# A change to a kernel

A Trainium2 kernel in raw Bass. Each change is traced through the code before it is run; then its result is given, and at the end why.

## The inputs

From the reference program:

~~~python
kernel_name = 'mk_adaln_attn_ffn_d2_seqx_r8_f1a274'
~~~

The reference program's inputs, by name, type and shape:

~~~text
x: float32 [4, 256, 256]
fside_BxSxS_0: float32 [4, 256, 256]
cond_512: float32 [4, 64]
L0_cond_w: float32 [256]
L0_cond_u: float32 [256]
L0_attn_Wq: float32 [256, 256]
L0_attn_Wk: float32 [256, 256]
L0_attn_Wv: float32 [256, 256]
L0_attn_Wo: float32 [256, 256]
L0_cond2_w: float32 [256]
L0_cond2_u: float32 [256]
L0_ffn_w1: float32 [1024, 256]
L0_ffn_g1: float32 [256]
L0_ffn_w2: float32 [1024, 256]
L0_ffn_g2: float32 [256]
L0_ffn_w3: float32 [256, 1024]
L0_ffn_g3: float32 [1024]
L1_cond_w: float32 [256]
L1_cond_u: float32 [256]
L1_attn_in_proj_w: float32 [1344, 256]
L1_attn_conv_w: float32 [768, 4]
L1_attn_conv_b: float32 [768]
L1_attn_dt_bias: float32 [64]
L1_attn_A_log: float32 [64]
L1_attn_D: float32 [64]
L1_attn_norm_w: float32 [512]
L1_attn_out_proj_w: float32 [256, 512]
L1_cond2_w: float32 [256]
L1_cond2_u: float32 [256]
L1_ffn_w_gate: float32 [8, 256]
L1_ffn_w1: float32 [8, 704, 256]
L1_ffn_w2: float32 [8, 256, 704]
L1_ffn_w3: float32 [8, 704, 256]
~~~

## The kernel

This version passes the check below. Parts that the changes do not touch are left out, as marked.

~~~python
import concourse.bass as bass
from concourse import mybir
from contextlib import ExitStack
from math import exp
P = 128
B, T, D = 4, 256, 256
N = B * T
CT = D // P
NT = N // P
HALF = 512
NCH = N // HALF
NH, HD = 16, 16
VW = 2 * HD
G4 = NH // 4
H = 1024
HT = H // P
DIN, NS, SH, SP_ = 512, 128, 64, 8
XT = DIN // P
Q = 32
NC = P // Q
# ... lines 21 to 42 left out
def build(nc, a, arow, ypair, out):
# ... lines 44 to 50 left out
    with ExitStack() as ctx:
        def sb(name, shape, dt=F):
            return ctx.enter_context(nc.sbuf_tensor(name, shape, dt))
        def sem(name):
            return ctx.enter_context(nc.semaphore(name))
        ARENA = 30 * 1024
        arena_at = (nc.sbuf_base + 31) // 32 * 32
        arena = sb("arena", [P, ARENA])
        K = 1024
# ... lines 60 to 62 left out
        xT = sb("xT", [P, CT, N])
        A = sb("A", [P, CT, N])
        R = sb("R", [P, 4, NCH, CT * HALF])
        ident = sb("ident", [P, P])
        identb = sb("identb", [P, P], BF)
        ones = sb("ones", [P, P])
# ... lines 69 to 73 left out
        notfirst = sb("notfirst", [P, T])
        hmask = sb("hmask", [P, 2])
        iota = sb("iota", [P, NE])
        condT = sb("condT", [64, B])
        wu = sb("wu", [P, 4, 2, CT])
# ... lines 79 to 91 left out
        tf = sb("tf", [P, B])
        hf = sb("hf", [P, B])
        cb = sb("cb", [P, B])
        ew = sb("ewx", [P, 4, CT])
        dec, omd, dq, rdq = (sb(n, [P, 4, CT, B]) for n in ("dec", "omd", "dq", "rdq"))
        wabs = sb("wabs", [P, 3])
        wsc = sb("wsc", [P, 3])
        winv = sb("winv", [P, 3])
        wat = sb("wat", [P, 3])
        wtmp = sb("wtmp", [P, 3])
# ... lines 102 to 105 left out
        ss3, msq3, root3, rms3, peak3, den3, oscale3, iscale3 = \
            (sb(n, [P, NT]) for n in ("ss3", "msq3", "root3", "rms3", "peak3", "den3", "oscale3", "iscale3"))
# ... lines 108 to 113 stand in the diff
        dmats = [sb(f"dmat{i}", [P, N]) for i in range(2)]
        wter = arena[:, 27 * K:30 * K].bitcast(BF).rearrange("p (w n) -> p w n", w=3)
        def by_half(o):
            return arena[:, o * K:(o + 2) * K].rearrange("p (c a n) -> p c a n", c=NCH, a=CT)
        qT, kT = [by_half(13), R[:, 0].rearrange("p c (a n) -> p c a n", a=CT)], by_half(15)
        zT = [arena[:, 17 * K + 512 * i:17 * K + 512 * (i + 1)] for i in range(2)]
        vv = arena[:, 18 * K:22 * K].rearrange("p (i h d) -> p i h d", i=NT, h=NH)
# ... lines 121 to 132 left out
        gb = arena[:, 0:H]
        diagg = arena[:, K:K + 2 * CT * P].rearrange("p (a l n) -> p a l n", a=CT, l=2)
        FO = K + 2 * CT * P
        def ffn(k, words=K):
# ... lines 137 to 164 left out
        xdt, hg, hgT = pair(20 * K + 512, 512), pair(21 * K + 512, 512), pair(22 * K + 512, 512)
# ... lines 166 to 182 left out
        rows = inproj[:].rearrange("p a n -> p (a n)")[:, 512:512 + NT * D].rearrange("p (i n) -> p i n", i=NT)
# ... lines 184 to 233 left out
        gid = sb("gid", [P, BLK], U32)
        PS = ctx.enter_context(nc.psum_tensor("PS", [P, 8, HALF], F))
# ... lines 236 to 242 stand in the diff
        ld_y = [sem(f"ld_y{i}") for i in range(4)]
# ... lines 244 to 258 stand in the diff
            def done(ins, name=own):
                count[name] = count.get(name, 0) + 1
                ins.then_inc(S[name], 1)
                eng.wait_ge(S[name], count[name])
# ... lines 263 to 265 left out
        block = ctx.enter_context(nc.Block())
        @block.sync
# ... lines 268 to 281 stand in the diff
            load(wqkv, a["wqkv"], "attn")
            load(wo, a["wo"], "attn")
            load(hmask[:], a["hmask"], "attn")
# ... lines 285 to 291 left out
            sp.wait_ge(S["dve_R"], 8)
            sp.wait_ge(S["act_euk"], 16)
# ... lines 294 to 317 left out
                    .then_inc(st_out, 16)
            sp.wait_ge(st_out, 16 * NT // 2)
# ... lines 320 to 326 stand in the diff
            pool.wait_ge(ld["const"], 6 * 16)
# ... lines 328 to 334 stand in the diff
                pool.tensor_tensor(root[:, t], msq[:, t], half[:].broadcast_to([P, 4]), ALU.pow).then_inc(S["pool_root"], 1)
                done(pool.tensor_tensor(rms1[:, t], msq[:, t], mhalf[:].broadcast_to([P, 4]), ALU.pow))
            def out_scales(c):
                t, four = slice(4 * c, 4 * c + 4), [P, 4, 2]
                pool.wait_ge(S["dve_den"], 8 + c + 1)
                done(pool.tensor_tensor(oscale[:, t, :], den[:, t, :], rms1[:, t].unsqueeze(2).broadcast_to(four), ALU.mult))
                pool.tensor_tensor(oscale[:, t, :], oscale[:, t, :], wat[:, 0:2].unsqueeze(1).broadcast_to(four), ALU.mult)\
                    .then_inc(S["pool_osc"], 1)
            def weighted(i):
# ... lines 344 to 346 left out
                pool.tensor_tensor(z3[i % 4], hh[i % 2], gb, ALU.mult).then_inc(S["pool_z3"], 1)
            def roots3(p):
# ... lines 349 to 351 left out
                pool.tensor_tensor(root3[:, t], msq3[:, t], half[:].broadcast_to([P, 2]), ALU.pow).then_inc(S["pool_root"], 1)
                done(pool.tensor_tensor(rms3[:, t], msq3[:, t], mhalf[:].broadcast_to([P, 2]), ALU.pow))
                done(pool.tensor_scalar(rms3[:, t], rms3[:, t], wat[:, 2:3], None, ALU.mult))
            def out_scales3(p):
                t = slice(2 * p, 2 * p + 2)
                pool.wait_ge(S["dve_scale3"], p + 1)
                pool.tensor_tensor(oscale3[:, t], den3[:, t], rms3[:, t], ALU.mult).then_inc(S["pool_osc"], 1)
# ... lines 359 to 368 left out
            roots3(NT // 2 - 1)
            out_scales3(NT // 2 - 1)
# ... lines 371 to 376 stand in the diff
                pool.wait_ge(S["act_seg"], 4 * i + 2 * half + 2)
                pool.wait_ge(S["dve_tok"], i + 1)
                part = lm[i % 2][:, 32 * half:32 * half + 32, :]
                pool.tensor_tensor(part, part, gm[i % 2].unsqueeze(1).broadcast_to([P, 32, Q]), ALU.mult).then_inc(S["pool_m"], 1)
# ... lines 381 to 387 stand in the diff
            steps(1)
            masked_decay(0, 0)
# ... lines 390 to 412 left out
        @block.scalar
        def _(act):
# ... lines 415 to 430 stand in the diff
                    ct, b = divmod(n, 2)
                    sc.activation(dmats[i % 2][:, n * T:(n + 1) * T], notfirst[:], ACT.Copy,
                                  scale=dec[:, m, ct, 2 * c + b:2 * c + b + 1]).then_inc(S["act_decay"], 1)
# ... lines 434 to 441 stand in the diff
                    act.wait_ge(S["dve_scan"], 2 * i - 1 + w)
                for n in range(4):
# ... lines 444 to 457 stand in the diff
                    act.wait_ge(S["dve_num"], i)
                for ct in range(CT):
                    cols = slice(ct * HALF, (ct + 1) * HALF)
                    sc.activation(sums[0][:, cols], fT[:, c, cols], ACT.Exp, bias=wu[:, m, 1, ct:ct + 1])\
                        .then_inc(S["act_euk"], 1)
            def reciprocal_guess(i):
                db, df = sums[3], sums[2]
                act.wait_ge(S["dve_den"], i + 1)
# ... lines 466 to 495 stand in the diff
                for e in range(2):
                    sc.activation(qT[e][:, c, mt, :], bank(b), ACT.Copy, scale=hmask[:, e:e + 1]).then_inc(S["act_q"], 1)
            def pt_copy(u):
# ... lines 499 to 502 left out
                if u == 4:
                    act.wait_ge(S["dve_tern"], 3)
                n = 512 * (tt + 1)
                sc.activation(pt(u)[:, 0:n], PSB[:, 4 * HALF:4 * HALF + n], ACT.Copy).then_inc(S["act_pt"], 1)
            def turned_sums(p):
                act.wait_ge(S["pe_r"], p + 1)
                sc.activation(rT[:, p % 2, :], PS[:, 6 + p % 2, 256:512], ACT.Copy).then_inc(S["act_rT"], 1)
            def weigh(u):
# ... lines 511 to 515 left out
                for j in range(4):
                    sc.activation(pr[u % 2][:, j, 0:n], PS[:, 2 * (u % 2) + j // 2, (j % 2) * 256:(j % 2) * 256 + n],
                                  ACT.Exp, bias=nmx[:, u % 2, j:j + 1],
                                  accum_out=esum[:, u // 2 % 2, 4 * (u % 2) + j:4 * (u % 2) + j + 1]).then_inc(S["act_exp"], 1)
            def gate_part(n):
# ... lines 521 to 523 left out
                if k == 4 and i < 7:
                    scaled_inputs(i + 1, 1)
                if k == 1:
                    reciprocal_guess(i)
                if k == 2 and i < 7:
                    decay(i + 1)
                if k == 3 and i < 7:
# ... lines 531 to 536 stand in the diff
                    pt_copy(u - 1)
                if u in (9, 10):
# ... lines 539 to 549 left out
            for c in range(2):
                act.wait_ge(S["dve_A"], 3 + c)
                sc.activation(sqf[c], A[:, :, c * HALF:(c + 1) * HALF], ACT.Square).then_inc(S["act_sq"], 1)
            def sigmoid_tiles(g):
                lo, hi = ROUTE[g]
                act.wait_ge(S["dve_x"], X_FFN + hi)
                sc.activation(A[:, :, lo * P:hi * P], xT[:, :, lo * P:hi * P], ACT.Sigmoid).then_inc(S["act_sg"], 1)
            def silu(i):
                act.wait_ge(S["pool_osc"], i // 4 + 1)
                for k in (2 * i, 2 * i + 1):
# ... lines 560 to 562 left out
                    sc.activation(sw[k % 2], bank(2 * (k % 2)), ACT.Silu, scale=oscale[:, i, 0:1]).then_inc(S["act_sw"], 1)
# ... lines 564 to 572 left out
            def out_rows(i):
                act.wait_ge(S["pe_o"], i + 1)
                act.wait_ge(S["pool_osc"], i // 2 + 3)
# ... lines 576 to 593 left out
            act.wait_ge(ld["ssd"], 12 * 16)
            sc.preload_act_table_set(LN_EXP)
            done(sc.activation(anegb[:], alog[:], ACT.Exp), "act_exw")
            for k in range(XT):
                sc.activation(outproj[:, k, :], outproj[:, k, :], ACT.Copy, scale=normw[:, k:k + 1]).then_inc(S["act_opw"], 1)
# ... lines 599 to 602 left out
            sc.activation(soft, soft, ACT.Ln, bias=1.0).then_inc(S["act_sp2"], 1)
            def conv_start(n):
                act.wait_ge(S["pe_xbc"], n + 4 if n < 3 else 2 * n + 2)
                k, b = XBC_ORDER[n], XBC_BANK[n]
                done(sc.activation(xc[:, k, :], PSB[:, b * HALF:(b + 2) * HALF], ACT.Identity,
                                   scale=convw[:, k, 3:4], bias=convb[:, k:k + 1]), "act_cv")
            def decay_exp(n):
                act.wait_ge(S["pe_w"], n + 1)
                b = 1 - n % 2
                if n < NC:
                    m = Q * (n + 1)
                    dst, src = ddt[0:m, n].rearrange("p i h -> p (i h)"), PS[0:m, b, :]
                elif n == NC:
                    dst, src = es.rearrange("p c i h -> p (c i h)"), bank(b)
                else:
                    dst, src = est.rearrange("p c i h -> p (c i h)"), bank(b, 256)
                sc.activation(dst, src, ACT.Exp).then_inc(S["act_w"], 1)
# ... lines 620 to 643 left out
            def state(i, c):
# ... lines 645 to 647 left out
                sc.activation(sst[:, c - 1, :], bank(4 + (c - 1) % 2), ACT.Copy).then_inc(S["act_s"], 1)
            def by_chunk(i):
# ... lines 650 to 652 left out
                for c in range(NC):
                    last = sc.activation(xbd[i % 2][:, :, c, :], xdt[i % 2].rearrange("p (h q) -> p h q", h=SH), ACT.Copy,
                                         scale=cmask[:, c:c + 1])
                last.then_inc(S["act_xbd"], 1)
            def turned(i):
                act.wait_ge(S["pe_t"], i + 1)
# ... lines 659 to 665 stand in the diff
                if i >= 2:
                    act.wait_ge(S["dve_x"], X_FFN + i - 1)
                done(sc.activation(rsb[i % 2], bank(3, P), ACT.Ln, scale=1.0 / DIN, bias=eps5[:]))
                sc.activation(rsb[i % 2], rsb[i % 2], ACT.Exp, scale=-0.5).then_inc(S["act_rs"], 1)
# ... lines 670 to 698 left out
            def token_rows(c):
                act.wait_ge(S["pe_at"], c + 5)
                sc.activation(rows[:, 4 * c:4 * c + 4, :], PSB[:, (4 + 2 * c) * HALF:(6 + 2 * c) * HALF].rearrange("p (i n) -> p i n", i=4),
                              ACT.Copy).then_inc(S["act_atok"], 1)
            def token_x(c):
                act.wait_ge(S["pe_xtok"], c + 1)
                sc.activation(xtok[:, 4 * c:4 * c + 4, :], PSB[:, (4 + 2 * c) * HALF:(6 + 2 * c) * HALF].rearrange("p (i n) -> p i n", i=4),
                              ACT.Copy).then_inc(S["act_xtok"], 1)
# ... lines 707 to 713 left out
            sc.activation(wt[:, 1, :], delta[:], ACT.Sigmoid, scale=-1.0).then_inc(S["act_xtok"], 1)
            act.wait_ge(S["dve_tokv"], 1)
            sc.activation(tokv[:].rearrange("p s i h v b -> p (s i h) v b")[:, :, 1, :], here[:].rearrange("p i (h b) -> p (i h) b", h=2),
                          ACT.Copy, scale=pcol[:]).then_inc(S["act_xtok"], 1)
            sc.preload_act_table(ACT.Silu)
            def turned_block(b):
# ... lines 720 to 722 left out
                sc.activation(xbT[b % 2].rearrange("p k n -> p (k n)"), bank(6, 256), ACT.Copy).then_inc(S["act_xbt"], 1)
            def silu_block(s):
                kind, u, w = STEPS[s][0], 3 * (s % 2), sl[s % 2]
                if s >= 2:
                    if STEPS[s - 2][0] == "whole":
                        act.wait_ge(S["dve_hb"], s - 1)
                    else:
                        act.wait_ge(S["pe_ht"], TURNED[s - 2])
# ... lines 731 to 740 left out
            def result(b):
# ... lines 742 to 744 left out
                sc.activation(yb[b % YB], bank(7, 256), ACT.Copy).then_inc(S["act_y"], 1)
# ... lines 746 to 756 left out
            for i in range(NT):
                if i % 2 == 0:
                    act.wait_ge(ld_y[i // 2], 32)
                sc.activation(yw[:, i, :], y01[:, 1, i, :], ACT.Copy, scale=wt[:, 1, i:i + 1]).then_inc(S["act_yw"], 1)
        @block.vector
# ... lines 762 to 791 stand in the diff
                x, y, name = (ekq, df, "act_ekq") if k == 1 else (ekvq[:], nf, "act_ekvq")
# ... lines 793 to 799 stand in the diff
                    done(v.tensor_tensor_scan(y[:, 0:N - 1][:, ::-1], dmat[:, 1:N][:, ::-1], y[:, 0:N - 1][:, ::-1], y[:, N - 1:N],
                                              ALU.mult, ALU.add), "dve_scan")
                if k == 0:
                    dve.wait_ge(S["act_euk"], CT * (i + 1))
                    done(v.scalar_tensor_tensor(df, g, E30, df, ALU.min, ALU.add), "dve_den")
                if k == 3:
                    done(v.scalar_tensor_tensor(g, g, E30, fc[:, c, :], ALU.min, ALU.mult))
                    done(v.tensor_tensor(nf, nf, g, ALU.add), "dve_num")
                if k == 5:
                    dve.wait_ge(S["act_guess"], i + 1)
                    done(v.scalar_tensor_tensor(df, df, 1e-8, db, ALU.max, ALU.mult))
                    done(v.scalar_tensor_tensor(df, df, 2.0, db, ALU.subtract, ALU.mult))
                if k == 6:
                    done(v.scalar_tensor_tensor(R[:, m, c, :], nf, -1.0, df, ALU.mult, ALU.mult), "dve_R")
            def gate(m, c):
                dve.wait_ge(S["act_sg"], 2 * m + c + 1)
# ... lines 816 to 836 stand in the diff
            gate_step(0, 3)
            gate_step(0, 5)
# ... lines 839 to 845 stand in the diff
                done(v.tensor_scalar(wter[:, w, :], R[:, 1 + w].rearrange("p c n -> p (c n)"), MAGIC, MAGIC,
                                     ALU.add, ALU.subtract), "dve_tern")
            dve.wait_ge(ld["const"], 6 * 16)
# ... lines 849 to 863 left out
            def normalise(p):
                dve.wait_ge(S["act_rT"], p + 1)
                o = 256 * (p % 2)
                done(v.tensor_tensor(zT[p // 2 % 2][:, o:o + 256], PS[:, 6 + p % 2, 0:256], rT[:, p % 2, :], ALU.mult), "dve_zn")
            def maxima(u):
# ... lines 869 to 872 left out
                src = PSB[:, 2 * (u % 2) * HALF:(2 * (u % 2) + 2) * HALF].rearrange("p (j s) -> p j s", j=4)
# ... lines 874 to 907 left out
            dve.wait_ge(S["act_atanh"], 1)
            done(v.tensor_scalar(wat[:], wat[:], 0.5 / 127.0, None, ALU.mult))
            dve.wait_ge(ld["gb"], 32)
# ... lines 911 to 919 left out
            def mean_squares(c):
                dve.wait_ge(S["pe_ss"], c + 1)
                done(v.tensor_scalar(msq[:, 4 * c:4 * c + 4], PS[:, 4 + 3 * c, 0:4], 1.0 / D, 1e-8, ALU.mult, ALU.add), "dve_msq")
            def denominators(c):
                t = slice(4 * c, 4 * c + 4)
                dve.wait_ge(S["pool_root"], c + 1)
# ... lines 926 to 928 left out
            def quantised(c):
                cols = slice(c * HALF, (c + 1) * HALF)
                dve.wait_ge(S["pe_rows"], c + 1)
# ... lines 932 to 961 left out
            def scales3(p):
                t = slice(2 * p, 2 * p + 2)
                dve.wait_ge(S["pool_root"], p + 3)
# ... lines 965 to 976 left out
                done(v.tensor_copy(hqT[i % 2], PS[:, 5 + i % 2, :].bitcast(BF).rearrange("p (k n) -> p k n", k=HT)), "dve_hqt")
            dve.wait_ge(S["pool_osc"], 2)
# ... lines 979 to 994 left out
            dve.wait_ge(ld["ssd"], 12 * 16)
            dve.wait_ge(S["act_exw"], 2)
# ... lines 997 to 1049 left out
            def gated(i):
# ... lines 1051 to 1061 left out
                    done(v.tensor_tensor(h4[:, :, 1:, :], u[:, :, 1:, :], g[:, :, 1:, :], ALU.mult), "dve_hg")
                else:
# ... lines 1064 to 1068 left out
                    done(v.tensor_tensor(h4, vv4, g, ALU.mult), "dve_hg")
            def add_out(i):
                dve.wait_ge(S["act_rs"], i + 1)
                t2 = t1.rearrange("p (a n) -> p a n", a=CT)
                done(v.tensor_tensor(t2, PS[:, 3, 256:512].rearrange("p (a n) -> p a n", a=CT),
                                     rsb[i % 2].unsqueeze(1).broadcast_to([P, CT, P]), ALU.mult))
# ... lines 1075 to 1081 stand in the diff
            for w in (xw[0][96:128, 0, :], xw[1][96:128, 0, :], btok0[0][96:128, :], btok0[1][96:128, :]):
                done(v.memset(w, 0.0))
# ... lines 1084 to 1098 left out
            def gate_tiles(g):
                lo, hi = ROUTE[g]
                dve.wait_ge(S["act_sg"], 7 + g)
                a_ = A[:, :, lo * P:hi * P]
                r_ = R[:, 3, lo // 4].rearrange("p (a n) -> p a n", a=CT)[:, :, lo % 4 * P:((hi - 1) % 4 + 1) * P]
                done(v.tensor_tensor(a_, a_, r_, ALU.mult), "dve_A")
# ... lines 1105 to 1127 left out
            def places(g):
                lo, hi = ROUTE[g]
                h = slice(lo, hi)
                dve.wait_ge(ld["route"], 7 * 16)
# ... lines 1132 to 1225 left out
            def turned_hidden(s):
                kind, u, h = STEPS[s][0], 3 * (s % 2), hb[s % 2]
                dve.wait_ge(S["pe_ht"], TURNED[s])
# ... lines 1229 to 1232 left out
                    done(v.tensor_copy(h[0:64, 640:768], PS[0:64, u + 1, 128:256]), "dve_ht")
# ... lines 1234 to 1236 left out
                    done(v.tensor_copy(h[0:64, 640:640 + UNIT], PS[0:64, u, 5 * UNIT:6 * UNIT]), "dve_ht")
# ... lines 1238 to 1244 left out
            for q in range(4):
# ... lines 1246 to 1248 left out
                dve.wait_ge(S["act_yw"], 2 * q + 2)
# ... lines 1250 to 1252 left out
        def _(pe):
            mm = nc.tensor.matmul
            def acc(dst, pairs, name=None):
                for n, (l, r) in enumerate(pairs):
                    last = mm(dst, l, r, start=(n == 0), stop=(n == len(pairs) - 1))
# ... lines 1258 to 1267 stand in the diff
                acc(bank(b), [(wqkv[:, qk, kt, mt * P:(mt + 1) * P], A[:, kt, ch * HALF:(ch + 1) * HALF]) for kt in range(CT)],
                    "pe_q" if qk == 0 else "pe_k")
            def value(i, dst):
                acc(dst, [(A[:, kt, i * P:(i + 1) * P], wqkv[:, 2, kt, :]) for kt in range(CT)], "pe_v")
            pe.wait_ge(S["dve_A"], 1)
# ... lines 1273 to 1275 left out
            pe.wait_ge(S["act_cond"], 1)
            pe.wait_ge(S["dve_winv"], 1)
            for i in range(4):
                value(i, bank(4 + i, D))
            def second_half(u):
                if u == 9:
                    pe.wait_ge(S["dve_A"], 2)
# ... lines 1283 to 1300 left out
            def scores(u):
# ... lines 1302 to 1309 left out
                ct, ch, t = g // 2, i // 4, (i % 4) * P
# ... lines 1311 to 1333 left out
            def values(u):
# ... lines 1335 to 1350 left out
                if u % 2:
                    pe.wait_ge(S["dve_rinv"], p + 1)
                    for h in range(8):
                        j, o = h % 4, 256 + 128 * (h // 4)
                        last = mm(PS[32 * j:32 * j + 32, 6 + p % 2, o:o + P], rinv[:, p % 2, h:h + 1].broadcast_to([P, VW]), ident[:],
                                  start=True, stop=True)
                    last.then_inc(S["pe_r"], 1)
            def project(i):
                pe.wait_ge(S["dve_zn"], 2 * i + 2)
                for mt in range(CT):
# ... lines 1361 to 1367 stand in the diff
            pe.wait_ge(S["dve_v"], 4)
            for u in range(34):
# ... lines 1370 to 1375 left out
                    values(u - 2)
                if u % 4 == 3 and 7 <= u < 32:
# ... lines 1378 to 1384 stand in the diff
                for i in (2 * p, 2 * p + 1):
                    o = bank(PEAK_BANK[p] + i % 2).rearrange("p (l a n) -> p a l n", l=2, a=CT)
                    for ct in range(CT):
                        last = mm(o[:, ct], A[:, ct, i * P:(i + 1) * P], diagg[:, ct], start=True, stop=True)
                last.then_inc(S["pe_at"], 1)
            def square_sums(c):
                pe.wait_ge(S["act_sq"], c + 1)
                for i in range(4):
                    last = acc(PS[:, 4 + 3 * c, i:i + 1], [(sqf[c][:, ct, i * P:(i + 1) * P], ones[:, 0:1]) for ct in range(CT)])
                last.then_inc(S["pe_ss"], 1)
            def scale_rows(c):
                pe.wait_ge(S["dve_iden"], c + 1)
                pe.wait_ge(S["dve_peak"], c + 2)
# ... lines 1398 to 1401 left out
                last.then_inc(S["pe_rows"], 1)
# ... lines 1403 to 1412 left out
            def turn_hidden(i):
                pe.wait_ge(S["dve_hq"], i + 1)
                if i >= 2:
                    pe.wait_ge(S["dve_hqt"], i - 1)
# ... lines 1417 to 1420 left out
            def down(i):
                pe.wait_ge(S["dve_hqt"], i + 1)
# ... lines 1423 to 1433 left out
            def steps_in(ch):
                pe.wait_ge(ld["ssd"], 12 * 16)
                pe.wait_ge(S["dve_A"], 5 + ch)
# ... lines 1437 to 1451 left out
            pe.wait_ge(S["dve_tern"], 3)
# ... lines 1453 to 1468 left out
            pe.wait_ge(S["dve_A"], 6)
# ... lines 1470 to 1492 left out
            def gate_in(i):
                if i < 2:
                    pe.wait_ge(S["act_w"], NC + 1 + i)
# ... lines 1496 to 1516 left out
                gate_in(i)
            def tokens_x(i):
# ... lines 1519 to 1525 stand in the diff
            def tokens_b(i):
                if 1 <= i <= 2:
# ... lines 1528 to 1534 left out
            def segments(i, j):
# ... lines 1536 to 1540 left out
                for r in range(2):
                    rows, cols = slice(64 * r, 64 * r + 64), [slice(64 * c, 64 * c + 64) for c in range(2)]
# ... lines 1543 to 1546 left out
            def first_states(i):
                pe.wait_ge(S["dve_xw"], i + 1)
                pe.wait_ge(S["dve_tok"], i + 1)
                if i:
                    pe.wait_ge(S["act_s"], SBEF[i - 1] + 3)
                    if i % 2 == 0:
                        pe.wait_ge(S["dve_hg"], i)
# ... lines 1554 to 1560 left out
            def state(i, c):
                pe.wait_ge(S["act_s"], SBEF[i] + c - 2)
                m = Q * c
                acc(bank(4 + (c - 1) % 2), [(btok[i % 2][0:m, :], xw[i % 2][0:m, c - 1, :])], "pe_s")
            def within(i):
# ... lines 1566 to 1572 stand in the diff
                        mm(o[column(l), :, c, :], xc[:, l, chunk_of(i, c)], diag[:, l, :], start=(c == 0), stop=False)
                pe.wait_ge(S["act_xbd"], i + 1)
                pe.wait_ge(S["pool_m"], 2 * i + 2)
                for h in range(16):
                    for l in range(XT):
# ... lines 1578 to 1580 left out
            def between(i):
# ... lines 1582 to 1586 left out
                if i % 2:
                    o = bank(5).rearrange("p (h c q) -> p h c q", h=16, c=NC)
                    for c in range(NC):
                        for l in range(XT):
                            last = acc(o[column(l), :, c, :], [(xc[:, 5, chunk_of(i, c)], sst[:, NC - 1, l * P:(l + 1) * P])])
                last.then_inc(S["pe_yo"], 1)
            def turn(i):
                pe.wait_ge(S["dve_hg"], i + 1)
                pe.wait_ge(S["dve_xw"], min(i + 3, NT))
                for c in range(NC):
# ... lines 1597 to 1603 stand in the diff
                if i == 0:
                    pe.wait_ge(S["act_opw"], XT)
                for mt in range(CT):
                    acc(PS[:, 3, 256 + mt * P:256 + (mt + 1) * P],
                        [(outproj[:, l, mt * P:(mt + 1) * P], hgT[i % 2][:, l * P:(l + 1) * P]) for l in range(XT)])
# ... lines 1609 to 1636 left out
            def logits(g, tiles):
                pe.wait_ge(S["dve_A"], 7 + g)
# ... lines 1639 to 1721 left out
            def up_block(s, part):
                kind = STEPS[s][0]
                if part == 0:
# ... lines 1725 to 1728 left out
                    if s >= 2:
                        if STEPS[s - 2][0] == "whole":
                            pe.wait_ge(S["dve_hb"], s - 1)
                        else:
                            pe.wait_ge(S["dve_ht"], TURNED[s - 2])
# ... lines 1734 to 1739 left out
            def turn_hidden(s):
# ... lines 1741 to 1747 left out
                last.then_inc(S["pe_ht"], 1)
            def down_block(s):
# ... lines 1750 to 1752 left out
                else:
                    pe.wait_ge(S["dve_ht"], TURNED[s])
# ... lines 1755 to 1797 left out
def arrange(x):
    import numpy as np
    f4 = np.float32
# ... lines 1801 to 1804 left out
    def rows(v):
        return np.ascontiguousarray(np.broadcast_to(v, (P,) + v.shape))
# ... lines 1807 to 1835 left out
    both = np.concatenate([w1[..., :full], w3[..., :full], w1[..., full:], w3[..., full:]], 3)
# ... lines 1837 to 1841 left out
    o["within_of"] = rows(np.array([[u // 2 for u in UNIT_OF],
                                    [LASTU - u if u >= LASTU + 1 - NE else NE for u in UNIT_OF]], dtype=f4))
    o["again"] = rows((np.arange(2 * NE) != NE).astype(f4))
    o["iop"] = rows(np.arange(UNIT, dtype=f4))
    o["pcol"] = np.arange(P, dtype=f4).reshape(P, 1)
    o["padrow"] = np.ascontiguousarray(np.arange(BLK * P, dtype=f4).reshape(BLK, P).T)
# ... lines 1848 to 1854 stand in the diff
    o["tri"] = (same & (r[:, None] <= r[None, :])).astype(f4)
    o["cmask"] = ((r[:, None] // Q) == np.arange(NC)[None, :]).astype(f4)
# ... lines 1857 to 1863 stand in the diff
def program(nc, arrays):
# ... lines 1865 to 1880 left out
~~~

## The check

Each version is built for the chip and then run in the instruction-level simulator with its race detector on. The run must end, and the outputs must be finite and agree with the reference within bounds. A version can fail by a data race, a semaphore race, a deadlock, NaN or inf, wrong values, a read of memory that it has not written, or a refusal by the build. The simulator fills memory that was never written with NaN and refuses most reads of bytes that still belong to an earlier tile. The race detector takes semaphore waits and drains, with what follows from them, as order. Queue order serves between TensorE's matmuls and transposes, except in the row-tile case below; on another engine it does not order a compute instruction's write after an earlier compute instruction's read, whatever the distance. It also counts as data races, when nothing orders them, two engines on one PSUM bank and 32-partition quadrant, reads included; two matmuls from different row tiles of one tiling mode into one bank and quadrant; and two Pool instructions in which different Q7 cores both read or both write the same 16 partitions, the cores being counted from each operand's start partition. A wait on an engine's compute instruction covers its earlier compute instructions. Most reads of SBUF or PSUM bytes last written under another tensor's name are refused, padding included.

## Change 1, to the kernel above

~~~diff
--- before.py
+++ after.py
@@ -108,6 +108,7 @@
         def halves(o):
             return arena[:, o * K:(o + 2) * K].rearrange("p (a n) -> p a n", a=CT)
         fT, fc, ek, ekv = halves(0), halves(2), halves(4), halves(6)
+        spent_abs = arena[:, 13 * K:15 * K]
         sums = [arena[:, w:w + K] for w in range(8 * K, 12 * K, K)]
         ekq, ekvq = arena[:, 12 * K:13 * K], sb("ekvq", [P, N])
         tiny = sb("tiny", [P, 2])
@@ -236,7 +237,7 @@
         PSB = PS[:, :, :].rearrange("p b n -> p (b n)")
         def bank(i, n=HALF):
             return PS[:, i, 0:n]
-        ld = {k: sem("ld_" + k) for k in ("x", "f", "const", "small", "ffn", "attn", "ssd", "gb", "route")}
+        ld = {k: sem("ld_" + k) for k in ("x", "f", "f1", "cond", "const", "small", "ffn", "attn", "ssd", "gb", "route")}
         ld_ring = [sem(f"ld_ring{i}") for i in range(RING)]
         ld_xin = [sem(f"ld_xin{i}") for i in range(XR)]
         ld_dn = [sem(f"ld_dn{i}") for i in range(RING)]
@@ -244,15 +245,15 @@
         st_row = sem("st_row")
         st_y = sem("st_y")
         st_out = sem("st_out")
-        NAMES = """dve_self act_self pool_self pe_cond act_cond dve_fmin act_euk dve_fc dve_den act_guess dve_R dve_scan
-            act_wabs act_ek pe_wsum dve_winv act_tanh dve_tern act_exw act_atanh dve_ln act_sg dve_A pe_q pe_k pe_v
+        NAMES = """dve_self act_self pool_self pe_sum dve_ones act_cond dve_fmin act_euk dve_fc dve_den act_guess dve_R dve_scan
+            act_wabs act_ek dve_winv act_tanh dve_tern act_exw act_atanh act_sg dve_A pe_q pe_k pe_v
             act_q dve_k dve_v pe_sc dve_max act_exp pe_pt act_pt pe_z dve_zn pe_wo dve_x pe_at act_atok dve_xq pe_h
             act_sw dve_h act_ss3 pool_z3 dve_scale3 act_y3 dve_hq pe_hqt pe_o act_o pe_ot pe_gate act_gate pe_xbc
             act_cv dve_cv act_xc pe_dt dve_sq act_sp2 dve_dt pe_tok dve_tok pool_stp pe_seg act_seg pool_m pe_yd
             pe_yo dve_hg act_opw pe_op pe_lg dve_mask pe_rank dve_tab pe_xtok act_xtok pe_xbt act_xbt act_si dve_hb
             pe_y act_y dve_tokv pe_ids dve_gid dve_out pe_up pe_w act_w dve_xdt dve_xw pe_s act_s act_xbd pe_t
-            act_hgt act_rs dve_dec act_decay pool_pad dve_rinv pe_r act_rT dve_num act_ekq act_ekvq act_sq act_yw
-            dve_hqt dve_iden dve_msq dve_peak pe_rows pe_ss pool_diag pool_osc pool_root dve_ht pe_ht""".split()
+            act_hgt act_rs dve_dec act_decay dve_rinv pe_r act_rT dve_num act_ekq act_ekvq act_sq act_yw
+            dve_hqt dve_iden dve_msq dve_peak pe_rows pe_ss pool_made pool_osc pool_root dve_ht pe_ht""".split()
         S = {n: sem(n) for n in NAMES}
         def chained(eng, own):
             count = {}
@@ -268,14 +269,12 @@
         def _(sp):
             def load(dst, src, group):
                 sp.dma_start(dst, src).then_inc(ld[group], 16)
-            load(fT, a["fT"], "f")
-            load(wu[:], a["wu"], "small")
-            load(condT[:], a["condT"], "small")
-            load(ones[:], a["ones"], "small")
-            load(notfirst[:], a["notfirst"], "small")
-            load(xT[:], a["xT"], "x")
+            load(condT[:], a["condT"], "cond")
+            load(fT[:, 0, :], a["fT"][:, 0, :], "f")
+            load(fT[:, 1, :], a["fT"][:, 1, :], "f1")
             for w, n in enumerate(("w1T", "w2T", "w3T")):
                 load(R[:, 1 + w].rearrange("p c n -> p (c n)"), a[n], "ffn")
+            load(xT[:], a["xT"], "x")
             for n, m in (("ident", ident), ("negmask", negmaskf), ("ugt", ugt), ("tri", tri),
                          ("step", step), ("iota", iota)):
                 load(m[:], a[n], "const")
@@ -320,7 +319,7 @@
         @block.gpsimd
         def _(pool):
             done = chained(pool, "pool_self")
-            pool.memset(vv[:, :, :, HD:VW], 0.0).then_inc(S["pool_pad"], 1)
+            pool.memset(vv[:, :, :, HD:VW], 0.0).then_inc(S["pool_made"], 1)
             done(pool.memset(half[:], 0.5))
             done(pool.memset(mhalf[:], -0.5))
             pool.wait_ge(ld["gb"], 32)
@@ -328,7 +327,7 @@
             for ct in range(CT):
                 for l in range(2):
                     last = pool.tensor_scalar(diagg[:, ct, l, :], ident[:], gcol[:, ct, l:l + 1], None, ALU.mult)
-            last.then_inc(S["pool_diag"], 1)
+            last.then_inc(S["pool_made"], 1)
             def roots(c):
                 t = slice(4 * c, 4 * c + 4)
                 pool.wait_ge(S["dve_msq"], c + 1)
@@ -371,6 +370,8 @@
             def steps(i):
                 if i >= 2:
                     pool.wait_ge(S["pe_seg"], 2 * (i - 1))
+                if i >= 3:
+                    pool.wait_ge(S["dve_hg"], i - 2)
                 pool.tensor_tensor(stp[i % 2], dAq[:, i].rearrange("p c j n -> p (c j n)").unsqueeze(2).broadcast_to([P, SH, Q]),
                                    step[:].unsqueeze(1).broadcast_to([P, SH, Q]), ALU.mult).then_inc(S["pool_stp"], 1)
             def masked_decay(i, half):
@@ -381,7 +382,7 @@
             pool.wait_ge(ld["ssd"], 12 * 16)
             for k in range(XT):
                 last = pool.tensor_scalar(diag[:, k, :], ident[:], dskip[:, k:k + 1], None, ALU.mult)
-            last.then_inc(S["pool_diag"], 1)
+            last.then_inc(S["pool_made"], 1)
             pool.wait_ge(S["dve_dt"], 3)
             steps(0)
             pool.wait_ge(S["pe_gate"], NT)
@@ -415,16 +416,17 @@
             done = chained(act, "act_self")
             sc = nc.scalar
             LN_EXP = "natural_log_exp_and_others"
-            sc.preload_act_table(ACT.Sigmoid)
-            act.wait_ge(S["pe_cond"], 1)
-            sc.activation(tf[:], bank(7, B), ACT.Sigmoid).then_inc(S["act_cond"], 1)
+            act.dma_start(wu[:], a["wu"]).then_inc(ld["small"], 16)
             sc.preload_act_table_set(LN_EXP)
-            act.wait_ge(ld["small"], 64)
+            act.wait_ge(S["pe_sum"], 1)
+            sc.activation(tf[:], bank(7, B), ACT.Exp, scale=-1.0).then_inc(S["act_cond"], 1)
+            act.wait_ge(ld["small"], 16)
             done(sc.activation(ew[:], wu[:, :, 0, :], ACT.Exp))
             sc.activation(ew[:], ew[:], ACT.Exp, scale=-1.0).then_inc(S["act_exw"], 1)
             def decay(i):
                 m, c = divmod(i, 2)
                 act.wait_ge(S["dve_dec"], 1)
+                act.wait_ge(S["dve_ones"], 1)
                 if i >= 2:
                     act.wait_ge(S["dve_scan"], 2 * (i - 1))
                 for n in range(4):
@@ -434,8 +436,7 @@
             def scaled_inputs(i, w):
                 m, c = divmod(i, 2)
                 src, dst, name = ((ek, ekq, "act_ekq"), (ekv, ekvq, "act_ekvq"))[w]
-                act.wait_ge(S["dve_dec"], 2)
-                act.wait_ge(S["act_ek"], c + 1)
+                act.wait_ge(S["act_ek"], 2 * c + 1)
                 if w:
                     act.wait_ge(S["dve_fc"], min(c, i) + 1)
                 if i:
@@ -444,14 +445,14 @@
                     ct, b = divmod(n, 2)
                     sc.activation(dst[:, n * T:(n + 1) * T], src[:, c, n * T:(n + 1) * T], ACT.Copy,
                                   scale=dq[:, m, ct, 2 * c + b:2 * c + b + 1]).then_inc(S[name], 1)
-            for ct in range(CT):
-                act.wait_ge(S["dve_fmin"], ct + 1)
-                sc.activation(ek[:, ct, :], ek[:, ct, :], ACT.Exp).then_inc(S["act_ek"], 1)
-                if ct == 0:
-                    scaled_inputs(0, 0)
-                decay(ct)
-                if ct == 0:
-                    scaled_inputs(0, 1)
+            def exp_inputs(c):
+                act.wait_ge(S["dve_fmin"], c + 1)
+                sc.activation(ek[:, c, :], ek[:, c, :], ACT.Exp).then_inc(S["act_ek"], 1)
+            def by_condition(c):
+                f4, s4 = (w[:, c, :].rearrange("p (a b t) -> p a b t", a=CT, b=B // NCH) for w in (fc, fT))
+                for b in range(B // NCH):
+                    last = sc.activation(f4[:, :, b, :], s4[:, :, b, :], ACT.Copy, scale=cb[:, 2 * c + b:2 * c + b + 1])
+                last.then_inc(S["act_ek"], 1)
             def bonus(i):
                 m, c = divmod(i, 2)
                 if i:
@@ -466,30 +467,36 @@
                 done(sc.activation(db, df, ACT.Relu, bias=tiny[:, 0:1]))
                 done(sc.activation(db, db, ACT.Ln, bias=tiny[:, 1:2]))
                 sc.activation(db, db, ACT.Exp, scale=-1.0).then_inc(S["act_guess"], 1)
-            bonus(0)
-            scaled_inputs(1, 0)
-            reciprocal_guess(0)
-            act.wait_ge(ld["ffn"], 48)
-            for w in range(3):
-                done(sc.activation(A[:].rearrange("p a n -> p (a n)"), R[:, 1 + w].rearrange("p c n -> p (c n)"), ACT.Abs,
-                                   accum_out=wabs[:, w:w + 1]), "act_wabs")
+            def absolute_sum(w):
+                done(sc.activation(spent_abs, R[:, 1 + w].rearrange("p c n -> p (c n)"), ACT.Abs, accum_out=wabs[:, w:w + 1]), "act_wabs")
             def sigmoid_x(m, c):
                 act.wait_ge(ld["x"], 16)
                 if m:
                     act.wait_ge(S["dve_x"], [0, 4, X_ATT + 4, X_FFN + 4][m] + 4 * c)
                 sc.activation(A[:, :, c * HALF:(c + 1) * HALF], xT[:, :, c * HALF:(c + 1) * HALF], ACT.Sigmoid)\
                     .then_inc(S["act_sg"], 1)
+            decay(0)
+            exp_inputs(0)
+            by_condition(0)
+            act.wait_ge(S["dve_dec"], 2)
+            scaled_inputs(0, 1)
+            bonus(0)
+            exp_inputs(1)
+            by_condition(1)
+            act.wait_ge(ld["ffn"], 48)
+            absolute_sum(0)
+            reciprocal_guess(0)
+            absolute_sum(1)
+            sc.preload_act_table(ACT.Sigmoid)
             sigmoid_x(0, 0)
+            absolute_sum(2)
             sigmoid_x(0, 1)
+            decay(1)
+            scaled_inputs(1, 0)
             act.wait_ge(S["dve_winv"], 1)
             for w in range(3):
                 wv = R[:, 1 + w].rearrange("p c n -> p (c n)")
                 sc.activation(wv, wv, ACT.Tanh, scale=winv[:, w:w + 1]).then_inc(S["act_tanh"], 1)
-            sc.preload_act_table_set(LN_EXP)
-            act.wait_ge(S["dve_ln"], 1)
-            sc.activation(wat[:], wtmp[:], ACT.Ln).then_inc(S["act_atanh"], 1)
-            bonus(1)
-            scaled_inputs(1, 1)
             act.wait_ge(ld["attn"], 48)
             def queries(c, mt, b):
                 act.wait_ge(S["pe_q"], CT * c + mt + 1)
@@ -531,6 +538,11 @@
                     bonus(i + 1)
             for mt in range(CT):
                 queries(0, mt, mt)
+            sc.preload_act_table_set(LN_EXP)
+            act.wait_ge(S["dve_winv"], 2)
+            sc.activation(wat[:], wtmp[:], ACT.Ln).then_inc(S["act_atanh"], 1)
+            bonus(1)
+            scaled_inputs(1, 1)
             for u in range(32):
                 weigh(u)
                 if u:
@@ -659,7 +671,7 @@
                 if i >= 2:
                     act.wait_ge(S["pe_op"], i - 1)
                 src = bank(2).rearrange("p (c l t) -> p l c t", c=NC, l=XT)
-                sc.activation(hgT[i % 2].rearrange("p (l c t) -> p l c t", l=XT, c=NC), src, ACT.Copy)
+                sc.activation(hgT[i % 2].rearrange("p (l c t) -> p l c t", l=XT, c=NC), src, ACT.Copy).then_inc(S["act_hgt"], 1)
                 sc.activation(sqT[i % 2].rearrange("p (l c t) -> p l c t", l=XT, c=NC), src, ACT.Square).then_inc(S["act_hgt"], 1)
             def inverse_root(i):
                 act.wait_ge(S["pe_op"], i + 1)
@@ -762,30 +774,37 @@
         def _(dve):
             done = chained(dve, "dve_self")
             v = nc.vector
-            dve.wait_ge(ld["f"], 16)
-            for ct in range(CT):
-                done(v.tensor_scalar(ek[:, ct, :], fT[:, ct, :], 30.0, None, ALU.min), "dve_fmin")
-            dve.wait_ge(S["act_exw"], 1)
+            done(v.memset(ones[:], 1.0))
+            done(v.memset(notfirst[:], 1.0))
+            done(v.memset(notfirst[:, 0:1], 0.0), "dve_ones")
+            done(v.memset(tiny[:, 0:1], -1e-8))
+            done(v.memset(tiny[:, 1:2], 1e-8))
+            def smallest(c):
+                dve.wait_ge(ld[("f", "f1")[c]], 16)
+                done(v.tensor_scalar(ek[:, c, :], fT[:, c, :], 30.0, None, ALU.min), "dve_fmin")
             dve.wait_ge(S["act_cond"], 1)
+            done(v.tensor_scalar(tf[:], tf[:], 1.0, None, ALU.add))
+            done(v.reciprocal(tf[:], tf[:]))
             done(v.tensor_scalar(hf[:], tf[:], 0.5, 0.5, ALU.mult, ALU.add))
             done(v.tensor_scalar(cb[:], tf[:], 0.2, 0.8, ALU.mult, ALU.add))
+            dve.wait_ge(S["act_exw"], 1)
             done(v.tensor_tensor(dec[:], ew[:].unsqueeze(3).broadcast_to([P, 4, CT, B]),
                                  hf[:].unsqueeze(1).unsqueeze(1).broadcast_to([P, 4, CT, B]), ALU.mult), "dve_dec")
             done(v.tensor_scalar(omd[:], dec[:], -1.0, 1.0, ALU.mult, ALU.add))
             done(v.scalar_tensor_tensor(dq[:], dec[:], 1.0, omd[:], ALU.add, ALU.mult))
             done(v.tensor_scalar(dq[:], dq[:], 1e-12, None, ALU.max), "dve_dec")
+            smallest(0)
             done(v.reciprocal(rdq[:], dq[:]))
-            done(v.memset(tiny[:, 0:1], -1e-8))
-            done(v.memset(tiny[:, 1:2], 1e-8))
-            dve.wait_ge(ld["small"], 64)
-            def tiles(w):
-                return w.rearrange("p (a b t) -> p a b t", a=CT, b=B // NCH)
-            def inputs(c):
-                bs = slice(c * B // NCH, (c + 1) * B // NCH)
-                done(v.tensor_tensor(tiles(fc[:, c, :]), tiles(fT[:, c, :]),
-                                     cb[:, bs].unsqueeze(1).unsqueeze(3).broadcast_to([P, CT, B // NCH, T]), ALU.mult))
-                dve.wait_ge(S["act_ek"], c + 1)
+            smallest(1)
+            def values_in(c):
+                dve.wait_ge(S["act_ek"], 2 * c + 2)
                 done(v.tensor_tensor(ekv[:, c, :], ek[:, c, :], fc[:, c, :], ALU.mult), "dve_fc")
+            def first_input():
+                dve.wait_ge(S["act_ek"], 1)
+                by_batch = [P, CT, B // NCH, T]
+                done(v.tensor_tensor(ekq.rearrange("p (a b t) -> p a b t", a=CT, b=B // NCH),
+                                     ek[:, 0, :].rearrange("p (a b t) -> p a b t", a=CT, b=B // NCH),
+                                     dq[:, 0, :, 0:B // NCH].unsqueeze(3).broadcast_to(by_batch), ALU.mult))
             def gate_step(i, k):
                 m, c = divmod(i, 2)
                 g, nf, df, db = sums
@@ -793,7 +812,10 @@
                 dmat = dmats[i % 2]
                 if k in (1, 2):
                     dve.wait_ge(S["act_decay"], 4 * (i + 1))
-                    dve.wait_ge(S[name], 4 * (i + 1))
+                    if k == 2:
+                        dve.wait_ge(S[name], 4 * (i + 1))
+                    elif i:
+                        dve.wait_ge(S[name], 4 * i)
                     done(v.tensor_tensor_scan(y, dmat[:, 0:N], x, 0.0, ALU.mult, ALU.add))
                     ends = y.rearrange("p (a b t) -> p a b t", a=CT, b=2)[:, :, :, T - 1]
                     done(v.tensor_tensor(ends, ends, rdq[:, m, :, 2 * c:2 * c + 2], ALU.mult))
@@ -816,21 +838,22 @@
                 a_ = A[:, :, c * HALF:(c + 1) * HALF]
                 done(v.tensor_tensor(a_, a_, R[:, m, c, :].rearrange("p (a n) -> p a n", a=CT), ALU.mult), "dve_A")
             def ternary_scales():
-                dve.wait_ge(S["pe_wsum"], 1)
+                dve.wait_ge(S["pe_sum"], 2)
                 done(v.tensor_scalar(wsc[:], bank(6, 3), 1.0 / (D * H), None, ALU.mult))
                 done(v.tensor_scalar(winv[:], wsc[:], 1e-8, None, ALU.add))
                 done(v.reciprocal(winv[:], winv[:]), "dve_winv")
                 done(v.tensor_scalar(wtmp[:], wsc[:], -1.0, 1.0, ALU.mult, ALU.add))
                 done(v.reciprocal(wtmp[:], wtmp[:]))
                 done(v.tensor_scalar(wsc[:], wsc[:], 1.0, None, ALU.add))
-                done(v.tensor_tensor(wtmp[:], wtmp[:], wsc[:], ALU.mult), "dve_ln")
+                done(v.tensor_tensor(wtmp[:], wtmp[:], wsc[:], ALU.mult), "dve_winv")
             def keys(c, mt, b):
                 dve.wait_ge(S["pe_k"], CT * c + mt + 1)
                 done(v.tensor_copy(kT[:, c, mt, :], bank(b)), "dve_k")
             def values(i, src, made):
                 dve.wait_ge(S["pe_v"], made)
                 done(v.tensor_copy(vv[:, i, :, 0:HD], src.rearrange("p (h d) -> p h d", h=NH)), "dve_v")
-            inputs(0)
+            first_input()
+            values_in(0)
             gate_step(0, 1)
             gate_step(0, 0)
             gate_step(0, 2)
@@ -839,7 +862,7 @@
             gate_step(0, 6)
             gate(0, 0)
             ternary_scales()
-            inputs(1)
+            values_in(1)
             gate_step(1, 1)
             def ternary(w):
                 dve.wait_ge(S["act_tanh"], w + 1)
@@ -1075,7 +1098,7 @@
                 sl = xT[:, :, i * P:(i + 1) * P]
                 done(v.tensor_tensor(sl, sl, t2, ALU.add), "dve_x")
             def square_sum(i):
-                dve.wait_ge(S["act_hgt"], i + 1)
+                dve.wait_ge(S["act_hgt"], 2 * i + 2)
                 if i >= 2:
                     dve.wait_ge(S["pe_op"], i - 1)
                 done(v.tensor_reduce(sq1[i % 2], sqT[i % 2].rearrange("p (l n) -> p n l", l=XT), X, ALU.add), "dve_sq")
@@ -1258,10 +1281,11 @@
                 if name:
                     last.then_inc(S[name], 1)
                 return last
-            pe.wait_ge(ld["small"], 64)
-            acc(bank(7, B), [(ones[0:64, :], condT[:, :])], "pe_cond")
+            pe.wait_ge(ld["cond"], 16)
+            pe.wait_ge(S["dve_ones"], 1)
+            acc(bank(7, B), [(ones[0:64, :], condT[:, :])], "pe_sum")
             pe.wait_ge(S["act_wabs"], 3)
-            acc(bank(6, 3), [(ones[:], wabs[:])], "pe_wsum")
+            acc(bank(6, 3), [(ones[:], wabs[:])], "pe_sum")
             pe.wait_ge(ld["attn"], 48)
             pe.wait_ge(ld["const"], 6 * 16)
             def query_or_key(ch, mt, qk, b):
@@ -1361,7 +1385,7 @@
                     last = acc(PS[:, 7, mt * P:(mt + 1) * P],
                                [(wo[:, g, mt * P:(mt + 1) * P], zT[i % 2][:, g * P:(g + 1) * P]) for g in range(4)])
                 last.then_inc(S["pe_wo"], 1)
-            pe.wait_ge(S["pool_pad"], 1)
+            pe.wait_ge(S["pool_made"], 1)
             pe.wait_ge(S["act_q"], 4)
             pe.wait_ge(S["dve_k"], 2)
             scores(0)
@@ -1378,7 +1402,7 @@
                     project((u - 7) // 4)
             project(7)
             def turn_in(p):
-                pe.wait_ge(S["pool_diag"], 1)
+                pe.wait_ge(S["pool_made"], 2)
                 pe.wait_ge(S["dve_A"], 3 + p // 2)
                 if p == 3:
                     pe.wait_ge(S["dve_peak"], 1)
@@ -1519,7 +1543,7 @@
                 if 1 <= i <= 2:
                     pe.wait_ge(S["dve_xw"], i)
                 if i >= 3:
-                    pe.wait_ge(S["act_hgt"], i - 2)
+                    pe.wait_ge(S["act_hgt"], 2 * (i - 2))
                 for k in range(XT):
                     last = nc.tensor.transpose(PS[:, 2, k * P:(k + 1) * P], xc[:, k, i * P:(i + 1) * P], ident[:])
                 last.then_inc(S["pe_tok"], 1)
@@ -1566,7 +1590,7 @@
                 if i:
                     pe.wait_ge(S["dve_hg"], i)
                 else:
-                    pe.wait_ge(S["pool_diag"], 2)
+                    pe.wait_ge(S["pool_made"], 3)
                 o = bank(6).rearrange("p (h c q) -> p h c q", h=16, c=NC)
                 for c in range(NC):
                     for l in range(XT):
@@ -1597,7 +1621,7 @@
                     last = nc.tensor.transpose(PS[:, 2, c * P:(c + 1) * P], hg[i % 2][:, c * P:(c + 1) * P], ident[:])
                 last.then_inc(S["pe_t"], 1)
             def output(i):
-                pe.wait_ge(S["act_hgt"], i + 1)
+                pe.wait_ge(S["act_hgt"], 2 * i + 1)
                 pe.wait_ge(S["dve_tok"], min(i + 3, NT))
                 if i >= NT - 2:
                     pe.wait_ge(S["dve_x"], X_FFN + i)
@@ -1848,7 +1872,6 @@
     o["tcol"] = rows((np.arange(2 * NT) - 2 * NT).astype(f4).reshape(2, NT))
     r = np.arange(P)
     o["ident"] = np.eye(P, dtype=f4)
-    o["ones"] = np.ones((P, P), f4)
     o["negmask"] = np.where(r[None, :] > r[:, None], -3.3e38, 0.0).astype(f4)
     same = (r[:, None] // Q) == (r[None, :] // Q)
     o["ugt"] = (same & (r[:, None] > r[None, :])).astype(f4)
@@ -1857,7 +1880,6 @@
     o["gtf"] = (r[:, None] > r[None, :]).astype(f4)
     o["lef"] = (r[:, None] <= r[None, :]).astype(f4)
     o["step"] = ((r[:, None] % Q) <= np.arange(Q)[None, :]).astype(f4)
-    o["notfirst"] = rows((np.arange(T) > 0).astype(f4))
     o["hmask"] = np.where((r[:, None] // HD % 2) == np.arange(2)[None, :], HD ** -0.5, 0.0).astype(f4)
     o["iota"] = rows(np.arange(NE, dtype=f4))
     return {k: np.ascontiguousarray(v) for k, v in o.items()}
~~~

### Trace

1. The hunks, in order.
   - `spent_abs`: new view, arena words 13K to 15K.
   - Semaphores: `ld` gains `f1`, `cond`. `NAMES` drops `pe_cond`, `pe_wsum`, `dve_ln`, `pool_pad`, `pool_diag` and gains `pe_sum`, `dve_ones`, `pool_made`.
   - Sync: `condT`, two halves of `fT`, the ffn weights, then `xT`; `ones`, `notfirst`, `wu` leave.
   - Pool: pad, `diagg`, `diag` all count `pool_made`; `steps(i)` gains a `dve_hg` wait for i >= 3.
   - Scalar: `wu` DMA, Exp instead of Sigmoid for `tf`, new `exp_inputs`, `by_condition`, `absolute_sum`, new start-up order; Ln, `bonus(1)`, `scaled_inputs(1, 1)` move behind `queries(0, ...)`; `act_hgt` counts twice per tile.
   - Vector: memsets for `ones`, `notfirst`, `tiny`; sigmoid finished by add and reciprocal; `smallest`, `values_in`, `first_input`; `act_ekq` counts shift; `dve_winv` counts 2.
   - Tensor: renamed waits; `tokens_b` waits 2(i-2), `output` waits 2i+1.
   - `arrange`: two host arrays go.

2. Semaphore total: five names out, three in, two load groups in, so zero growth. `spent_abs` is a view, so SBUF does not grow.

3. `spent_abs`. Its size is 2048 words and `R[:, 1 + w]` gives NCH*CT*HALF = 2048. Does it hit live bytes? `ekq` ends at 13K, `ekvq` is separate, and `kT` starts at 15K. `qT[0]` is `by_half(13)`, the same bytes, written by scalar `queries`. Each `absolute_sum` goes through `done(..., "act_wabs")`, which waits for its completion, so the three writes and the later `qT[0]` write are ordered. Locations of `wqkv` and `wo` are left out, but both are needed while `qT[0]` is being filled or used, so they cannot share it. Closed.

4. Constants. DVE writes `ones`, then `notfirst`, then column 0, all through `done`, the last counting `dve_ones` to 1. PE waits `dve_ones` 1 and `ld["cond"]` 16 before `acc(bank(7, B), ...)`. Scalar `decay` waits `dve_ones` 1 before it reads `notfirst`. `tiny` is first read in `reciprocal_guess(0)`, behind `dve_den` 1. No uninitialised read.

5. The sigmoid. ACT waits `pe_sum` 1 and writes exp(-x) to `tf`; DVE waits `act_cond` 1, adds 1 and takes the reciprocal, which is 1/(1+exp(-x)). Every step is chained, so the in-place reads are fresh. The set `natural_log_exp_and_others` holds exp and ln. `bank(7)` is reused by `value(3, bank(7, D))` behind `pe.wait_ge(S["act_cond"], 1)`.

6. `wu` comes on the ACT queue with 16 on `ld["small"]`; ACT waits 16 before `ew`. Printed readers of `wu` are ACT's. The DVE wait `small` 64 went, but `notfirst` and `ones` are now DVE's own work.

7. `fT` halves. `smallest(0)` waits `f`, `smallest(1)` waits `f1`. Does ACT's `by_condition(c)` read `fT[:, c, :]` without a DMA wait? It follows `exp_inputs(c)`, which waited `dve_fmin` c+1, and DVE had waited for that half. `cb` is written before `dec`, and `decay(0)` waited `dve_dec` 1. Shapes: f4[:, :, b, :] is [P, 2, 256], with scale column 2c+b, the batches the old broadcast used.

8. `act_ek` counts: exp(0)=1, condition(0)=2, exp(1)=3, condition(1)=4. `first_input` waits 1, `values_in(0)` 2, `values_in(1)` 4, `scaled_inputs` 2c+1, i.e. 1 or 3. Each count covers what its waiter reads of `ek` and `fc`. `fc[:, c, :]` readers on DVE follow `values_in(c)`; gate_step(0, 3) uses half 0 after count 2.

9. `ekq`. For i=0 DVE writes it: `ek[:, 0, :]` as [P, 2, 2, 256] times `dq[:, 0, :, 0:2]` broadcast to that shape, `done`. Both operands are in SBUF and legal. gate_step(0, 1) has no name wait. For i=1 `scaled_inputs(1, 0)` waits `dve_scan` 1, i.e. the scan of (0, 1), then adds 4; gate_step(1, 1) waits 4*1. For i=7 the total is 28 and the wait is 28. For w=1 the count is still 4(i+1), since `scaled_inputs(0, 1)` stays on ACT. The dropped `dve_dec` 2 wait stands before that call. Consistent.

10. Start-up deadlock, by hand. DVE: memsets, `act_cond` (PE needs only `cond` and `dve_ones`), `act_exw`, `dve_dec` 2, `dve_fmin` 1 and 2, `act_ek` 1 and 2, `dve_fc` 1. ACT: decay(0), exp(0), condition(0), `dve_fc` 1, `ekvq`, `bonus(0)`, so `act_euk` reaches 2 and gate_step(0, 0) goes through. ACT then takes half 1, one absolute sum and `dve_den` 1, giving `act_guess` 1. gate(0, 0) needs `act_sg` 1, given before `absolute_sum(2)`. `ternary_scales` needs `pe_sum` 2, hence `act_wabs` 3, which does not wait on DVE's gate. ACT next gives `act_decay` 8 and `act_ekq` 4 before its `dve_winv` 1 wait, so gate_step(1, 1) proceeds.

11. The moved tail. `bonus(1)` now stands behind `queries(0, 0..1)`, needing `pe_q` 2. PE projects those after `dve_A` 1, from gate(0, 0). Could DVE sit in gate_step(1, 0) waiting for `act_euk` 4 while PE waits for DVE? PE lines 1273 to 1275 are left out; the printed requirements before the queries are `cond`, `dve_ones`, `act_wabs` 3, `attn`, `const` and `dve_A` 1, all met earlier, so the printed lines form no cycle. `wat` reads `wtmp` behind `dve_winv` 2, the last of its chain. `scaled_inputs(1, 1)` needs `dve_scan` 2, already made.

12. Tables: Sigmoid is preloaded after `reciprocal_guess(0)`, then Abs, Copy and Tanh, which the Trainium skill's ScalarE page places with sigmoid or in every set; LN_EXP returns before Ln. Numerically sound.

13. Merged counts. `pool_made`: the pad memset is covered by the chained `done` of `half`, then `diagg` 2, `diag` 3; PE waits 1, 2, 3. One engine, in order. `pe_sum` 2 follows `act_wabs` 3, which comes long after count 1. No ambiguous wait.

14. `act_hgt`. Copy(i) gives 2i+1, Square(i) 2i+2. `output(i)` reads `hgT`, made by Copy, at 2i+1. `square_sum(i)` reads `sqT` at 2i+2. `tokens_b(3)` waits 2, the full tile 0, as before. ScalarE is strict FIFO by the skill's TensorE page, and a wait covers earlier ones. The suspicion: Square(i) may still read bank 2 when PE next writes it with `turn(i+1)`, a bank conflict. `turn` has no `act_hgt` wait.

15. Following that: `inverse_root(i)` reads `bank(3, P)` after `pe_op` i+1, the sum of `sq1`. `square_sum` protects `sq1` reuse with `pe_op` i-1, so PE's read of `sq1` lies before `pe_op`, and `sq1` comes from DVE after `act_hgt` 2i+2. PE's wait on `dve_sq` is in left-out lines 1609 on, but that read needs it. So PE passes Square(i) before it finishes `output(i)`, and `turn(i+1)` follows if it is issued after; the loop order is left out. Bank 3 written early in `output` is not bank 2.

16. `steps(i)` with `dve_hg` i-2: steps(3) waits for gated(0), steps(7) for gated(4). gated(0) needs `pool_m` 2, both halves of tile 0. `steps(3)` already waits `pe_seg` 4, i.e. tiles 0 and 1 segmented. A cycle would need Pool to issue steps(3) before masked_decay(0, 1), or PE to need segments(3) before between(0), with only two `stp` buffers. The loop is left out; the printed prologue (steps one tile ahead of the mask) points away from it.

17. `fT` bytes are later reused by `gb`, whose load waits `dve_R` 8 and `act_euk` 16; `by_condition` precedes the last of those bonuses on ACT. `A` loses its scratch use and `sigmoid_x` writes it whole.

18. Weighing: no certain fault appears. The riskiest access is Square(i)'s read of bank 2 after `output` was relaxed to `2 * i + 1`, held by `dve.wait_ge(S["act_hgt"], 2 * i + 2)` through `sq1` to PE. The remaining risk lies in the unprinted loop orders. The forecast is a pass.

Verdict before the run: it passes the check (chance of passing: 85 in 100).

### Result

The version failed with a data race.

~~~text
PsumBankConflict: PSUM bank conflict (core 0): PE WRITE(PS) and the earlier Activation READ(PS) both use PSUM bank 2, partitions 0-31, and nothing orders them: the earlier instruction is Activation instruction #534 and engine PE is only synchronized with Activation instructions through #533.
Prior Instruction I-1934 : ACT Activation out=[dt.float32@arena_set+24064:[[30720, 128], [1, 512]]] in=[dt.float32@PS_set+1024:[[4096, 128], [32, 4], [128, 4], [1, 32]], 0, 1, 0] func=ActivationFunctionType.Square  update:S[act_hgt]++1
Current Instruction I-6829 :  PE Matmult wait:S[dve_xw]>=8 out=[dt.float32@PS_set+1024:[[4096, 128], [1, 128]]] in=[dt.float32@ident_set:[[128, 128], [1, 128]], dt.float32@arena_set+22528:[[30720, 128], [1, 128]]] start_tensor_calc=True stop_tensor_calc=True is_transpose=True tile_size=(128, 128) tile_position=(0, 0) 
~~~

## Trying a fix

PE's transpose in `turn` writes PSUM bank 2 while Activation #534, the Square in `turned`, may still read it; PE is ordered only through #533. That is likely the Copy just ahead, counted by the changed `output` wait `2 * i + 1`; the old wait covered both reads. `dve_xw` 8 means `turn(5)` or later. For `turn(5)`, `tokens_b(7)`, likely ahead of it, waits 10, which is Square(4). No `tokens_b` follows for `turn(6)` and `turn(7)`. Step 14 suspected this; step 15 closed it through `dve_sq`, whose PE wait likely comes after the next `turn`. The repair must order `turn(i)` behind Square(i-1), count `2 * i`. A wait in `turn` guards the overwrite itself and keeps `output` relaxed; `square_sum` and `tokens_b` already count the Square.

~~~diff
--- before.py
+++ after.py
@@ -1616,4 +1616,6 @@
                 last.then_inc(S["pe_yo"], 1)
             def turn(i):
+                if i:
+                    pe.wait_ge(S["act_hgt"], 2 * i)
                 pe.wait_ge(S["dve_hg"], i + 1)
                 pe.wait_ge(S["dve_xw"], min(i + 3, NT))
~~~

Count `2 * i` is complete exactly when Square(i-1) has finished, so `turn(i)` cannot meet that read. No deadlock arises: Square(i-1) follows its Copy on ACT without a wait between, and Copy(i) cannot count before `turn(i)`. Space is unchanged. One risk remains: Square(7) has no later `turn`, so a bank 2 write in left-out routing lines must come behind Square(7), for instance through PE's use of `dve_sq` 8. That is likely, so a pass is expected. Chance of passing: 86 in 100.

The patched version passed the check.

The run confirms that a PE wait on Square(i-1) in `turn` removes the reported conflict; it was not run on a chip. The patch cures the fault and keeps the early `output`, giving up only the overlap of `turn(i)` with that Square. "`tokens_b(7)`" and "`tokens_b` already count the Square" are false: that wait stands in `tokens_x`. Its place before `turn(5)`, the `dve_sq` order and the routing lines were guessed.

## Why change 1 failed

The deciding rule is in the check: two engines on one PSUM bank and 32-partition quadrant are a data race when nothing orders them, reads included; the Trainium skill's PSUM page says that two engines must not use one bank and quadrant at the same time. Before the change only the Square counted `act_hgt`, and `output(i)` waited i+1, so once PE had passed that wait it was behind both reads of tile i; that `turn(i + 1)` follows `output(i)` on PE rests on a loop that is left out. The changed wait `2 * i + 1` is met by the Copy, which is printed directly ahead of the Square, and the report has PE ordered only through the instruction before the Square.

The PSUM page says that an overlap raises `PSUM_COLLISION` and that colliding readers mostly get wrong data, so a chip is exposed too; how often the two would overlap was not run.

The trace in hindsight. Step 14 found the right pair: "`turn` has no `act_hgt` wait." Steps 1 and 14 also put the `2 * (i - 2)` wait in `tokens_b`; lines 1519 to 1525 stand in `tokens_x`, before `def tokens_b(i)`. That wait is a real PE wait on a Square, but its last use, at i = 7, covers the Squares only up to Square(4), so it cannot protect `turn(6)` or `turn(7)`.

Step 15 then closed the suspicion wrongly. It assumed that PE takes the square-sum wait before it issues `turn(i + 1)`; its own words were "if it is issued after". No printed PE line gives that order, and the report shows that it does not hold for at least one tile. The `pe_op` wait in `inverse_root` holds back ACT, and the `act_hgt` wait in `square_sum` holds back DVE; neither by itself holds PE. Step 18 named the `square_sum` wait as what holds the access, and forecast a pass over that open risk.

Step 16's possible cycle over `steps(i)` did not occur: the patched version keeps that wait and passes.

To carry over. When a completion count is split so that a consumer may start after the first of two reads of a PSUM bank, find the next access to that bank and quadrant by any engine other than the reader's, and require that its engine has by then waited for the second read, directly or through a chain of waits. A wait held by a third engine does not serve unless the accessing engine is shown to have waited on its result first.
